# A change to a kernel

A Trainium2 kernel in raw Bass for eight cores. Each change is traced through the code before it is run; then its result is given, and at the end why.

## The inputs

From the reference program:

~~~python
kernel_name = 'mk_sandwich_d1_jaxref_1024_862c37'
def setup_inputs(seed: int = 0):
    np.random.seed(seed)
    _w = jnp.asarray
    def _L0_attn_setup():
        import jax, jax.numpy as jnp
        import numpy as np
        B, T = (4, 4096)
        D_MODEL, N_HEADS = (1024, 16)
        N_SINKS, WINDOW = (4, 512)
        D_HEAD = D_MODEL // N_HEADS
        key = jax.random.key(seed)
        k1, k2, k3, k4, k5 = jax.random.split(key, 5)
        s = D_MODEL ** (-0.5)
        x = jax.random.normal(k1, (B, T, D_MODEL), dtype=jnp.float32)
        Wq = jax.random.normal(k2, (D_MODEL, D_MODEL), dtype=jnp.float32) * s
        Wk = jax.random.normal(k3, (D_MODEL, D_MODEL), dtype=jnp.float32) * s
        Wv = jax.random.normal(k4, (D_MODEL, D_MODEL), dtype=jnp.float32) * s
        Wo = jax.random.normal(k5, (D_MODEL, D_MODEL), dtype=jnp.float32) * s
        return {'x': x, 'Wq': Wq, 'Wk': Wk, 'Wv': Wv, 'Wo': Wo}
    _L0_attn_in = _L0_attn_setup()
    def _L0_ffn_setup():
        import jax, jax.numpy as jnp
        import numpy as np
        def _bitlinear(x, w_latent):
            scale = jax.lax.stop_gradient(jnp.clip(jnp.mean(jnp.abs(w_latent), axis=1, keepdims=True), 1e-05, None))
            tern = jnp.clip(jnp.round(w_latent / scale), -1.0, 1.0)
            w = w_latent + jax.lax.stop_gradient(tern - w_latent)
            return x @ (w * scale).T
        key = jax.random.key(seed)
        ks = jax.random.split(key, 6)
        dim, hidden, rank = (1024, 4096, 16)
        B, S = (4, 4096)
        x = jax.random.normal(ks[0], (B, S, dim), dtype=jnp.float32)
        w_fc = 0.02 * jax.random.normal(ks[1], (hidden, dim), dtype=jnp.float32)
        w_proj = 0.02 * jax.random.normal(ks[2], (dim, hidden), dtype=jnp.float32)
        u = 0.02 * jax.random.normal(ks[3], (hidden, rank), dtype=jnp.float32)
        v = 0.02 * jax.random.normal(ks[4], (rank, dim), dtype=jnp.float32)
        fast_b = jax.random.normal(ks[5], (rank, rank), dtype=jnp.float32)
        gate = jnp.float32(0.05)
        return {'x': x, 'fast_b': fast_b, 'w_fc': w_fc, 'w_proj': w_proj, 'u': u, 'v': v, 'gate': gate}
    _L0_ffn_in = _L0_ffn_setup()
    _d = {
        "L0_attn_x": _L0_attn_in["x"],
        "L0_attn_Wq": _L0_attn_in["Wq"],
        "L0_attn_Wk": _L0_attn_in["Wk"],
        "L0_attn_Wv": _L0_attn_in["Wv"],
        "L0_attn_Wo": _L0_attn_in["Wo"],
        "L0_ffn_fast_b": _L0_ffn_in["fast_b"],
        "L0_ffn_w_fc": _L0_ffn_in["w_fc"],
        "L0_ffn_w_proj": _L0_ffn_in["w_proj"],
        "L0_ffn_u": _L0_ffn_in["u"],
        "L0_ffn_v": _L0_ffn_in["v"],
        "L0_ffn_gate": _L0_ffn_in["gate"],
    }
    _x0 = _d["L0_attn_x"]
    _d["L0_attn_x"] = jax.random.normal(jax.random.fold_in(jax.random.key(seed), 1), (2, 16384, 1024), dtype=_x0.dtype)
    del _x0
    return _d
~~~

## The kernel

This version passes the check below. Parts that the changes do not touch are left out, as marked.

~~~python
import numpy as np
from contextlib import ExitStack
import concourse.bass as bass
import concourse.mybir as mybir
from concourse.bass_utils import run_bass_kernel_spmd
F32 = mybir.dt.float32
BF16 = mybir.dt.bfloat16
FP8 = mybir.dt.float8e4
AF = mybir.ActivationFunctionType
ALU = mybir.AluOpType
AX = mybir.AxisListType
B, T, D = 2, 16384, 1024
HF, R = 4096, 16
NH, DH, SINKS, WIN, CTX = 16, 64, 4, 512, 516
CPB = 4
ACT_TOT = 516
ACT0 = T - ACT_TOT
NACT = ACT_TOT // CPB
NIN = ACT0 // CPB
TOK = NIN + NACT
EPS = 1e-5
NEG = -1.0e9
TT = 512
NTILE = TOK // TT
NSUB = TT // 128
NI = TOK // 128
ROWB = TOK - 256
DCN = D // 128
HCN = HF // 128
OCN = D // 128
NFU = HF // 128
NPU = OCN * 4
NUNIT = NFU + NPU
GRP = 4
NSLOT = 6
AHEAD = 5
def build_nc():
    nc = bass.Bass("TRN2", target_bir_lowering=False)
    DI = lambda n, s: nc.dram_tensor(n, s, F32, kind="ExternalInput")
# ... lines 40 to 46 left out
    t_cvec = DI("cvec", [128, 8])
    t_crow = DI("crow", [1, 128])
    t_id = DI("ident", [128, 128])
    t_nid = DI("nident", [128, 128])
    t_wq = DI("wq", [2 * 128, DCN * 512])
    t_wk = DI("wk", [2 * 128, DCN * 512])
    t_wv = DI("wv", [2 * 128, DCN * 512])
# ... lines 54 to 57 left out
    t_v = DI("v", [R, D])
    t_fbT = DI("fbT", [R, R])
    t_gate = DI("gate", [R, 1])
    t_xa = nc.dram_tensor("xa", [NACT, D], F32, kind="Internal")
    t_out = nc.dram_tensor("out", [TOK, D], F32, kind="ExternalOutput")
    with ExitStack() as octx:
        sbuf = lambda n, s, dt: octx.enter_context(nc.sbuf_tensor(n, s, dt))
# ... lines 65 to 67 left out
        oscb = sbuf("oscb", [128, D], F32)
        cvec = sbuf("cvecs", [128, 8], F32)
        identb = sbuf("identb", [128, 128], BF16)
        nidentb = sbuf("nidentb", [128, 128], BF16)
        identf = sbuf("identf", [128, 128], F32)
        gfold = sbuf("gfold", [16, D], BF16)
        fcb = [octx.enter_context(nc.psum_tensor(f"fcb{i}", [128, 512], F32))
               for i in range(3)]
        pjp = octx.enter_context(nc.psum_tensor("pjp", [128, 1024], F32))
        xp = octx.enter_context(nc.psum_tensor("xp", [128, 1024], F32))
        pt = octx.enter_context(nc.psum_tensor("pt", [128, 1024], BF16))
        pjb = [pjp[:, 0:512], pjp[:, 512:1024]]
        pair = [xp, pjp]
        pbk = [fcb[0], fcb[1], fcb[2], pjb[0], pjb[1], xp[:, 0:512],
               xp[:, 512:1024]]
        ST = pbk[6]
        BC = pbk[2]
        with ExitStack() as actx:
            asb = lambda n, s, dt: actx.enter_context(nc.sbuf_tensor(n, s, dt))
# ... lines 87 to 102 left out
            AO = asb("AO", [128, DCN * NACT], F32)
# ... lines 104 to 107 left out
        with ExitStack() as bctx:
            bsb = lambda n, s, dt: bctx.enter_context(nc.sbuf_tensor(n, s, dt))
            r2 = bsb("r2", [128, HCN * TT], BF16)
            xnT = bsb("xnT", [128, DCN * TT], BF16)
            xn = [bsb(f"xn{i}", [128, D], BF16) for i in range(2)]
            rpp = [bsb(f"rpp{i}", [128, TT], F32) for i in range(2)]
            abr = [bsb(f"abr{i}", [128, 2 * D], BF16) for i in range(3)]
            absd = bsb("absd", [128, D], BF16)
            usd = bsb("usd", [128, 2 * GRP * R], BF16)
            uTs = bsb("uTs", [16, 2 * GRP * 128], BF16)
            xs = [bsb(f"xs{i}", [128, D], F32) for i in range(2)]
            stg = [bsb(f"stg{i}", [128, D], F32) for i in range(NSLOT)]
            us = bsb("us", [128, NFU * R], F32)
            vsb = bsb("vsb", [16, D], F32)
            fbTf = bsb("fbTf", [16, R], F32)
            fbTg = bsb("fbTg", [16, R], F32)
            gatef = bsb("gatef", [16, 1], F32)
            wsum = bsb("wsum", [128, NUNIT], F32)
            thr = bsb("thr", [128, NFU + OCN], F32)
            nthr = bsb("nthr", [128, NFU + OCN], F32)
# ... lines 128 to 138 left out
        negones_b = cvecb[:, 5:6]
        eps_p1 = cvec[0:1, 3:4]
        idf1 = cvec[0:1, 0:1]
        xr = stg[0:2]
        yy = stg[2:4]
        lnscr3 = v3(lnscr, 512)
        sfc3 = v3(s_fc, HF)
        us3 = v3(us, R)
        ctxn3 = v3(ctxn, CTX)
        Kt3 = v3(Kt, CTX)
        Qt3 = v3(Qt, NACT)
        xnq3 = v3(xnq, NACT)
# ... lines 151 to 157 left out
        AOA = AO[:, 0:D]
        AOB = Kt[0:1, 2064:2064 + 2 * D].bitcast(F32)
        eps_p = cvec[:, 3:4]
        P_A = lnscr[:, 0:CTX]
# ... lines 162 to 166 left out
        P_B = lnscr[0:1, 2524:2524 + CTX]
# ... lines 168 to 171 left out
        NU = 32
        LN_ACT = 9
        def big(unit):
            return pbk[unit % 2]
        def group_of(n):
            return n // GRP
        def spj_cols(n):
            q, k = divmod(n - NFU, 4)
            return s_pj[:].rearrange("p (c o) -> p c o", o=D)[
                :, 8 * k:8 * k + 8, q * 128:q * 128 + 128]
        sem = lambda n: octx.enter_context(nc.semaphore(n))
        d_in = sem("d_in")
        d_cst = sem("d_cst")
# ... lines 185 to 187 left out
        d_w = sem("d_w")
# ... lines 189 to 224 left out
        p_g = sem("p_g")
# ... lines 226 to 229 left out
        p_ut = sem("p_ut")
        a_ut = sem("a_ut")
        v_ab = sem("v_ab")
        p_un = sem("p_un")
        a_ev = sem("a_ev")
        p_osc = sem("p_osc")
        a_osc = sem("a_osc")
        p_fc = sem("p_fc")
        a_rl = sem("a_rl")
        v_r2 = sem("v_r2")
        p_pj = sem("p_pj")
# ... lines 241 to 245 left out
        v_y = sem("v_y")
# ... lines 247 to 254 left out
        def _(sync):
            for dst, src in [(cvec, t_cvec), (crow, t_crow)]:
                sync.dma_start(dst[:], src[:, :]).then_inc(d_in, 16)
            sync.dma_start(xact3, dview(t_xaT)).then_inc(d_in, 16)
            for g in range(9):
                if g > 0:
                    sync.wait_ge(l_out, g)
                sync.dma_start(
                    ctxXg3[:, :, 0:gsz[g]],
                    dview(t_ctx[:, gof[g]:gof[g] + gsz[g]])
                ).then_inc(d_ctx, 16)
            def wload(n):
                if n >= NSLOT:
                    sync.wait_ge(v_ab, n - NSLOT + 1)
                if n < NFU:
                    src = t_wfc[n * 128:(n + 1) * 128, :]
                else:
                    q, k = divmod(n - NFU, 4)
                    src = t_wpj[q * 128:(q + 1) * 128, k * D:(k + 1) * D]
                sync.dma_start(stg[n % NSLOT][:], src).then_inc(
                    d_stg[n % NSLOT], 16)
            for dst, src in [(vsb, t_v), (fbTf, t_fbT), (gatef, t_gate),
                             (identf, t_id)]:
                sync.dma_start(dst[:], src[:, :]).then_inc(d_w, 16)
            sync.dma_start(us3, t_u.rearrange("(c p) r -> p c r", p=128)
                           ).then_inc(d_w, 16)
            sync.dma_start(xs[0][:], t_x[0:128, :]).then_inc(d_xs[0], 16)
            sync.dma_start(xs[1][:], t_x[128:256, :]).then_inc(d_xs[1], 16)
            for n in range(NSLOT):
                wload(n)
            sync.dma_start(xA, t_x[TOK - 128:TOK, :]).then_inc(d_act, 16)
            sync.dma_start(xB, t_x[ROWB:ROWB + 1, :]).then_inc(d_act, 16)
            sync.wait_ge(v_att, 1)
            sync.dma_start(t_xa[0:128, :], AOA).then_inc(d_xaw, 16)
            sync.dma_start(t_xa[128:129, :], AOB).then_inc(d_xaw, 16)
            sync.wait_ge(d_xaw, 32)
            def load(dst, i, landed):
                if i == NI - 1:
                    sync.dma_start(dst[:], t_xa[0:128, :]).then_inc(landed,
                                                                    16)
                    return
                sync.dma_start(dst[:], t_x[i * 128:(i + 1) * 128, :]
                               ).then_inc(landed, 16)
                if i == NI - 2:
                    sync.wait_ge(landed, 16 * (i // 2 + 1))
                    sync.dma_start(dst[0:1, :], t_xa[128:129, :]
                                   ).then_inc(landed, 16)
            def after_norm1(i):
                if i + 2 < NI:
                    sync.wait_ge(v_xn, i + 1)
                    load(xs[i % 2], i + 2, d_xs[i % 2])
            def after_norm2(i):
                sync.wait_ge(v_out, i + 1)
                sync.dma_start(t_out[i * 128:(i + 1) * 128, :], yy[i % 2][:]
                               ).then_inc(d_out[i % 2], 16)
                if i + 2 < NI:
                    load(xr[i % 2], i + 2, d_xr[i % 2])
            after_norm1(0)
            after_norm1(1)
            for n in range(NSLOT, NUNIT):
                if n == 12:
                    after_norm1(2)
                    after_norm1(3)
                wload(n)
            sync.wait_ge(v_ab, NUNIT)
            load(xr[0], 0, d_xr[0])
            load(xr[1], 1, d_xr[1])
# ... lines 322 to 332 left out
            after_norm2(NI - 1)
            sync.wait_ge(d_out[0], 16 * (NI // 2))
            sync.wait_ge(d_out[1], 16 * (NI // 2))
        @block.gpsimd
        def _(gp):
            gp.dma_start(cvecb[:], t_cvec[:, :]).then_inc(d_cst, 16)
            gp.dma_start(identb[:], t_id[:, :]).then_inc(d_cst, 16)
            gp.dma_start(nidentb[:], t_nid[:, :]).then_inc(d_cst, 16)
            for dst, src in [(mwAs, t_mwA), (mwBs, t_mwB), (msAs, t_msA),
                             (msBs, t_msB)]:
                gp.dma_start(dst[:], src[:, :]).then_inc(d_msk, 16)
            gp.dma_start(wbuf[:], t_wk[0:128, :]).then_inc(d_wb, 16)
            gp.wait_ge(p_big, 4)
            gp.dma_start(wbuf[:], t_wk[128:256, :]).then_inc(d_wb, 16)
            gp.wait_ge(p_big, 8)
            gp.dma_start(wbuf[:], t_wq[0:128, :]).then_inc(d_wb, 16)
            gp.wait_ge(p_big, 12)
            gp.dma_start(wbuf[:], t_wq[128:256, :]).then_inc(d_wb, 16)
            gp.wait_ge(p_big, 16)
            gp.dma_start(wbuf[:], t_wv[0:128, :]).then_inc(d_wb, 16)
            gp.wait_ge(p_v, 8)
            gp.dma_start(wbuf[:], t_wv[128:256, :]).then_inc(d_wb, 16)
            gp.wait_ge(p_v, 16)
            gp.dma_start(wbuf[:], t_wo[0:128, :]).then_inc(d_wb, 16)
            gp.wait_ge(p_wo, 1)
            gp.dma_start(wbuf[:], t_wo[128:256, :]).then_inc(d_wb, 16)
        @block.tensor
        def _(te):
            def ln_stats(i, scr):
                if i > 0:
                    te.wait_ge(l_out, i)
                for dc in range(DCN):
                    mm = te.matmul(ST[0:1, 0:512], ones_b,
                                   scr[:, dc * 512:dc * 512 + 512],
                                   start=(dc == 0), stop=(dc == DCN - 1))
                mm.then_inc(l_stat, 1)
            def ln_bcast(i, W):
                te.wait_ge(l_mr, i + 1)
                te.matmul(ST[:, 0:W], crow[:], srow[0:1, 256:256 + W],
                          start=True, stop=True)
                te.matmul(ST[:, 256:256 + W], crow[:],
                          srow[0:1, 512:512 + W],
                          start=True, stop=True).then_inc(l_bc, 1)
            def att_K(u):
                if u in (0, 4):
# ... lines 378 to 387 left out
                for dci in range(DCN):
                    mm = te.matmul(
# ... lines 390 to 392 left out
                        start=(dci == 0), stop=(dci == DCN - 1))
                mm.then_inc(p_big, 1)
            def att_Q(c):
                if c in (0, 4):
# ... lines 397 to 404 left out
                for dci in range(DCN):
                    mm = te.matmul(
# ... lines 407 to 409 left out
                        start=(dci == 0), stop=(dci == DCN - 1))
                mm.then_inc(p_big, 1)
            def att_H(h):
                dc = h // 2
# ... lines 414 to 420 left out
                for kc in range(5):
                    for dci in range(DCN):
                        mm = te.matmul(
# ... lines 424 to 426 left out
                            start=(dci == 0), stop=(dci == DCN - 1))
                mm.then_inc(p_v, 1)
                if h > 0:
                    te.wait_ge(v_sA, h)
# ... lines 431 to 439 left out
                te.matmul(BC[0:1, 8:12], Qt3[pbq:pbq + 64, dc, 128:129],
                          Kt3[pbq:pbq + 64, dc, 0:4],
                          start=True, stop=True).then_inc(p_s, 1)
                te.wait_ge(v_pn, h + 1)
                if h > 0:
# ... lines 445 to 463 left out
                for kc in range(5):
                    mm = te.matmul(pbk[5][pbq:pbq + 64, roff + 128:roff + 129],
                                   Vh[0:ksz[kc], 64 * kc:64 * kc + 64],
                                   PTb[0:ksz[kc], kc:kc + 1],
                                   start=(kc == 0), stop=(kc == 4))
                mm.then_inc(p_o, 1)
            te.wait_ge(d_in, 48)
            te.wait_ge(d_cst, 48)
            te.wait_ge(v_zero, 1)
            for i in range(9):
                te.wait_ge(l_cast, i + 1)
# ... lines 475 to 488 left out
            for half in range(2):
# ... lines 490 to 496 left out
                for dci in range(DCN):
                    mm = te.matmul(pbk[2 + half][0:1, 0:512],
                                   O_s3[:, dci, 128:129], wbuf3[:, dci, :],
                                   start=(dci == 0), stop=(dci == DCN - 1))
                mm.then_inc(p_wo, 1)
            def turn(i):
                te.wait_ge(v_xn, i + 1)
                if i > 0:
                    te.wait_ge(a_xt, i)
                for dc in range(DCN):
                    tr = te.transpose(pt[:, dc * 128:dc * 128 + 128],
                                      xn[i % 2][:, dc * 128:dc * 128 + 128],
                                      identb[:])
                tr.then_inc(p_xt, 1)
            def fc(j, hc):
                n = HCN * j + hc
                if n > 2:
                    te.wait_ge(v_r2, n - 2)
                if j == 0:
                    te.wait_ge(a_ev, hc + 1)
                if j == 1 and hc in (1, 2):
                    te.wait_ge(a_osc, hc)
                for dci in range(DCN):
                    mm = te.matmul(
                        fcb[n % 3][:, 0:TT],
                        s_fc[:, dci * HF + hc * 128:dci * HF + hc * 128 + 128],
                        xnT[:, dci * TT:(dci + 1) * TT],
                        start=(dci == 0), stop=(dci == DCN - 1))
                mm.then_inc(p_fc, 1)
            def proj(i, half):
                j, s = divmod(i, NSUB)
                n = 2 * i + half
                if n > 1:
                    te.wait_ge(v_y, n - 1)
                for hc in range(HCN):
                    if s == 0 and half == 0:
                        te.wait_ge(v_r2, HCN * j + hc + 1)
                    mm = te.matmul(
                        pjb[half],
                        r2[:, hc * TT + s * 128:hc * TT + s * 128 + 128],
                        s_pj[:, hc * D + half * 512:
                             hc * D + half * 512 + 512],
                        start=(hc == 0), stop=(hc == HCN - 1))
                mm.then_inc(p_pj, 1)
            def ut(g):
                te.wait_ge(v_us, g + 1)
                if g > 0:
                    te.wait_ge(a_ut, g)
                for k in range(GRP):
                    c = ((g % 2) * GRP + k) * R
                    tr = te.transpose(pt[0:16, k * 128:k * 128 + 128],
                                      usd[:, c:c + R], identb[:])
                tr.then_inc(p_ut, 1)
            def unit(n):
                dst = pair[n % 2]
                if n > 1:
                    te.wait_ge(a_ev, n - 1)
                if n < NFU:
                    te.wait_ge(a_ut, n // GRP + 1)
                te.wait_ge(v_ab, n + 1)
                ab = abr[n % 3]
                for blk in range(DCN):
                    cols = slice(blk * 128, blk * 128 + 128)
                    if n < NFU:
                        g, k = divmod(n, GRP)
                        c = ((g % 2) * GRP + k) * 128
                        te.matmul(dst[:, cols], gfold[0:16, cols],
                                  uTs[0:16, c:c + 128],
                                  start=True, stop=False)
                    te.matmul(dst[:, cols], ab[:, cols], identb[:],
                              start=(n >= NFU), stop=False)
                    mm = te.matmul(dst[:, cols],
                                   ab[:, D + blk * 128:D + blk * 128 + 128],
                                   nidentb[:], start=False, stop=True)
                mm.then_inc(p_un, 1)
            def out_scale(q):
                if q == 0:
                    te.wait_ge(v_r2, HCN)
                te.wait_ge(v_thr, NFU // GRP + q + 1)
                te.matmul(fcb[q // 4][:, (q % 4) * 128:(q % 4) * 128 + 128],
                          thr[:, NFU + q:NFU + q + 1].broadcast_to((128, 128)),
                          identf[:], start=True, stop=True).then_inc(p_osc, 1)
            te.wait_ge(v_att, 1)
            te.wait_ge(a_fbg, 1)
            te.wait_ge(d_w, 80)
            for half in range(2):
                mm = te.matmul(pjb[half][0:16, :], fbTg[:],
                               vsb[0:16, half * 512:half * 512 + 512],
                               start=True, stop=True)
            mm.then_inc(p_g, 1)
            for i in range(NSUB):
                turn(i)
            te.wait_ge(a_xt, NSUB)
            te.wait_ge(a_g, 1)
            ut(0)
            for n in range(NUNIT):
                if n % GRP == 2 and n + 2 < NFU:
                    ut(n // GRP + 1)
                unit(n)
                if 1 <= n <= HCN:
                    fc(0, n - 1)
                if n > NFU and n % GRP == 2:
                    out_scale((n - NFU) // 4)
            te.wait_ge(a_ev, NUNIT)
            for j in range(NTILE):
                i = NSUB * j
                if j > 0:
                    te.wait_ge(a_xt, i + 4)
                    for hc in range(HCN):
                        fc(j, hc)
                for s in range(NSUB):
                    proj(i + s, 0)
                    if j + 1 < NTILE and s == 3:
                        turn(i + 7)
                    proj(i + s, 1)
# ... lines 612 to 614 left out
        def _(sc):
            own = [0]
            def settled(inst):
                own[0] += 1
                inst.then_inc(a_own, 1)
                sc.wait_ge(a_own, own[0])
            def ln_cast(i, src3, W):
                if i > 0:
                    sc.wait_ge(l_stat, i)
                sc.activation(lnscr3[:, :, 0:W], src3, AF.Copy)
                sc.activation(lnscr3[:, :, 256:256 + W], src3,
                              AF.Square).then_inc(l_cast, 1)
            def ln_rstd(i, W):
                sc.wait_ge(l_var, i + 1)
                settled(sc.activation(srow[0:1, 512:512 + W],
                                      srow[0:1, 256:256 + W], AF.Ln,
                                      bias=eps_p1))
                sc.activation(srow[0:1, 256:256 + W], srow[0:1, 512:512 + W],
                              AF.Exp, scale=-0.5).then_inc(l_rstd, 1)
            def att_K(u):
                sc.wait_ge(p_big, u + 1)
                sc.activation(Kt3[:, u, 4:516], big(u)[:, 0:512], AF.Copy)
                sc.activation(Kt3[:, u, 0:4], BC[:, 0:4],
                              AF.Copy).then_inc(a_k, 1)
            def att_Q(c):
                sc.wait_ge(p_big, 8 + c + 1)
                sc.activation(Qt3[:, c, :], big(c)[:, 0:NACT],
                              AF.Copy).then_inc(a_q, 1)
            def att_H(h):
                dc = h // 2
# ... lines 645 to 668 left out
                sc.activation(PTb[0:SINKS, 0:1], pt[0:SINKS, 640:641],
                              AF.Copy).then_inc(a_pt, 1)
                if h % 2 == 1:
                    sc.wait_ge(p_o, h + 1)
                    sc.activation(O_s3[:, dc, :],
                                  pbk[5][:, 130 * (dc % 2):
                                         130 * (dc % 2) + 129],
                                  AF.Copy).then_inc(a_o, 1)
            sc.wait_ge(d_in, 48)
            sc.wait_ge(v_zero, 1)
# ... lines 679 to 685 left out
            for u in range(NU):
# ... lines 687 to 690 left out
                else:
                    att_H(u - 16)
            def rstd(dst, tmp, var):
                n = var.shape[0]
                settled(sc.activation(tmp, var, AF.Ln, bias=eps_p[0:n, :]))
                return sc.activation(dst, tmp, AF.Exp, scale=-0.5)
# ... lines 697 to 700 left out
            def rstd1(i):
                sc.wait_ge(v_x1, i + 1)
                rstd(rs1[:, i:i + 1], lv1[:, i:i + 1],
                     mv1[:, 2 * i + 1:2 * i + 2]).then_inc(a_x1, 1)
            def rstd2(i):
                sc.wait_ge(v_y2, i + 1)
                rstd(rs2[:, i:i + 1], lv2[:, i:i + 1],
                     mv2[:, 2 * i + 1:2 * i + 2]).then_inc(a_y2, 1)
            def turned(i):
                s = i % NSUB
                sc.wait_ge(p_xt, i + 1)
                sc.activation(xnT3[:, :, s * 128:s * 128 + 128],
                              pt[:].rearrange("p (c t) -> p c t", t=128),
                              AF.Copy).then_inc(a_xt, 1)
            def relu(j, hc):
                n = HCN * j + hc
                if n > 1:
                    sc.wait_ge(v_r2, n - 1)
                sc.wait_ge(p_fc, n + 1)
                sc.activation(rpp[n % 2][:], fcb[n % 3][:, 0:TT], AF.Relu,
                              scale=hsc2[:, hc:hc + 1]).then_inc(a_rl, 1)
            def abssum(n):
                sc.wait_ge(d_stg[n % NSLOT], 16 * (n // NSLOT + 1))
                if n > 0:
                    sc.wait_ge(a_abs, n)
                sc.activation(absd[:], stg[n % NSLOT][:], AF.Abs,
                              accum_out=wsum[:, n:n + 1]).then_inc(a_abs, 1)
            def evac(n):
                sc.wait_ge(p_un, n + 1)
                src = pair[n % 2][:].rearrange("p (c t) -> p c t", t=128)
                dst = (sfc3[:, :, n * 128:n * 128 + 128] if n < NFU else
                       spj_cols(n))
                if n < NFU:
                    sc.activation(dst, src, AF.Copy).then_inc(a_ev, 1)
                else:
                    sc.activation(dst, src, AF.Copy,
                                  saturate=False).then_inc(a_ev, 1)
            def ut_copy(g):
                if g > 1:
                    sc.wait_ge(p_un, GRP * (g - 1))
                sc.wait_ge(p_ut, g + 1)
                sc.activation(uTs[0:16, (g % 2) * 512:(g % 2) * 512 + 512],
                              pt[0:16, 0:512], AF.Copy).then_inc(a_ut, 1)
            sc.wait_ge(v_att, 1)
            sc.wait_ge(d_w, 80)
            sc.activation(fbTg[:], fbTf[:], AF.Copy,
                          scale=gatef[0:16, 0:1]).then_inc(a_fbg, 1)
            for i in range(NSUB):
                rstd1(i)
                abssum(i)
            sc.wait_ge(p_g, 1)
            sc.activation(gfold[:], pjp[0:16, :], AF.Copy,
                          scale=0.5).then_inc(a_g, 1)
            for i in range(NSUB):
                turned(i)
            abssum(4)
            ut_copy(0)
            for n in range(NUNIT):
                if n + AHEAD < NUNIT:
                    abssum(n + AHEAD)
                if n % GRP == 2 and n + 2 < NFU:
                    ut_copy(n // GRP + 1)
                evac(n)
                if 1 <= n <= HCN:
                    relu(0, n - 1)
            for half in range(2):
                sc.wait_ge(p_osc, 4 * half + 4)
                sc.activation(oscb[:, half * 512:half * 512 + 512],
                              fcb[half][:, 0:512], AF.Copy,
                              scale=8.0).then_inc(a_osc, 1)
            for j in range(NTILE):
                i = NSUB * j
                more = j + 1 < NTILE
# ... lines 774 to 795 left out
        def _(ve):
            own = [0]
            def settled(inst):
                own[0] += 1
                inst.then_inc(v_own, 1)
                ve.wait_ge(v_own, own[0])
            def ln_rows(i, W):
# ... lines 803 to 813 left out
                ve.tensor_mul(srow[0:1, 512:512 + W], srow[0:1, 0:W],
                              srow[0:1, 256:256 + W]).then_inc(l_mr, 1)
            def bcast(lo, W):
                return ST[:, lo:lo + W].unsqueeze(1).broadcast_to(
                    (128, DCN, W))
            def ln_mul(i, t3, src3, W):
                ve.wait_ge(l_bc, i + 1)
                settled(ve.tensor_tensor(t3, src3, bcast(0, W), ALU.mult))
            def ln_sub(t3, dst3, W):
                ve.tensor_tensor(dst3, t3, bcast(256, W),
                                 ALU.subtract).then_inc(l_out, 1)
            def att_H(h):
                if h == 0:
# ... lines 827 to 860 left out
            for i in range(9):
                W = gsz[i]
# ... lines 863 to 898 left out
            def norm1(i):
                ve.wait_ge(d_xs[i % 2], 16 * (i // 2 + 1)
                           + (16 if i == NI - 2 else 0))
                ve.bn_stats(st6[:, 0:6], xs[i % 2][:, 0:512])
                settled(ve.bn_stats(st6[:, 6:12], xs[i % 2][:, 512:1024]))
                ve.bn_aggr(mv1[:, 2 * i:2 * i + 2], st6[:]).then_inc(v_x1, 1)
                ve.wait_ge(a_x1, i + 1)
                if i > 1:
                    ve.wait_ge(p_xt, i - 1)
                ve.tensor_scalar(xn[i % 2][:], xs[i % 2][:],
                                 mv1[:, 2 * i:2 * i + 1], rs1[:, i:i + 1],
                                 ALU.subtract, ALU.mult).then_inc(v_xn, 1)
            def scaled(i):
                if i > 1:
                    ve.wait_ge(d_out[i % 2], 16 * (i // 2))
                for half in range(2):
                    n = 2 * i + half
                    cols = slice(512 * half, 512 * half + 512)
                    ve.wait_ge(p_pj, n + 1)
                    ve.tensor_tensor(yy[i % 2][:, cols], pjb[half],
                                     oscb[:, cols], ALU.mult).then_inc(v_y, 1)
                    ve.wait_ge(v_y, n + 1)
                    ve.bn_stats(st6[:, 6 * half:6 * half + 6],
                                yy[i % 2][:, cols]).then_inc(v_st, 1)
            def stats2(i):
                ve.wait_ge(v_st, 2 * i + 2)
                ve.bn_aggr(mv2[:, 2 * i:2 * i + 2], st6[:]).then_inc(v_y2, 1)
            def norm2(i):
                ve.wait_ge(a_y2, i + 1)
                settled(ve.tensor_scalar(yy[i % 2][:], yy[i % 2][:],
                                         mv2[:, 2 * i:2 * i + 1],
                                         rs2[:, i:i + 1],
                                         ALU.subtract, ALU.mult))
            def plus_x(i):
                ve.wait_ge(d_xr[i % 2], 16 * (i // 2 + 1)
                           + (16 if i == NI - 2 else 0))
                ve.tensor_tensor(yy[i % 2][:], yy[i % 2][:], xr[i % 2][:],
                                 ALU.add).then_inc(v_out, 1)
            def square(j, hc):
                n = HCN * j + hc
                ve.wait_ge(a_rl, n + 1)
                ve.tensor_tensor(r2[:, hc * TT:(hc + 1) * TT],
                                 fcb[n % 3][:, 0:TT], rpp[n % 2][:],
                                 ALU.mult).then_inc(v_r2, 1)
            def finish(i):
                scaled(i)
                stats2(i)
                norm2(i)
                plus_x(i)
            def group(g):
                ve.wait_ge(a_abs, GRP * g + GRP)
                c = slice(GRP * g, GRP * g + GRP)
                if g < NFU // GRP:
                    settled(ve.tensor_scalar(thr[:, c], wsum[:, c], 0.5 / D,
                                             0.5e-5, ALU.mult, ALU.max))
                    ve.tensor_scalar(nthr[:, c], thr[:, c], -1.0, None,
                                     ALU.mult)
                    ve.tensor_tensor(hsc2[:, c], thr[:, c], thr[:, c],
                                     ALU.mult).then_inc(v_thr, 1)
                    settled(ve.reciprocal(rthr[:, c], thr[:, c]))
                    if g > 1:
                        ve.wait_ge(p_ut, g - 1)
                    ve.tensor_tensor(
                        usd[:, (g % 2) * GRP * R:(g % 2 + 1) * GRP * R
                            ].rearrange("p (c r) -> p c r", r=R),
                        us3[:, c, :],
                        rthr[:, c].unsqueeze(2).broadcast_to((128, GRP, R)),
                        ALU.mult).then_inc(v_us, 1)
                else:
                    q = NFU + g - NFU // GRP
                    settled(ve.reduce_sum(thr[:, q:q + 1], wsum[:, c],
                                          axis=AX.X))
                    settled(ve.tensor_scalar(thr[:, q:q + 1], thr[:, q:q + 1],
                                             0.5 / HF, 0.5e-5, ALU.mult,
                                             ALU.max))
                    ve.tensor_scalar(nthr[:, q:q + 1], thr[:, q:q + 1], -1.0,
                                     None, ALU.mult).then_inc(v_thr, 1)
                ve.wait_ge(v_thr, g + 1)
            def cut(n):
                g = n // GRP
                if n % GRP == 0:
                    group(g)
                c = n if n < NFU else NFU + g - NFU // GRP
                if n > 2:
                    ve.wait_ge(p_un, n - 2)
                ve.tensor_scalar(abr[n % 3][:, 0:D], stg[n % NSLOT][:],
                                 thr[:, c:c + 1], None, ALU.is_gt)
                ve.tensor_scalar(abr[n % 3][:, D:2 * D], stg[n % NSLOT][:],
                                 nthr[:, c:c + 1], None,
                                 ALU.is_lt).then_inc(v_ab, 1)
            ve.wait_ge(d_xaw, 32)
            ve.wait_ge(d_w, 80)
            for i in range(NSUB):
                norm1(i)
            cut(0)
            cut(1)
            for n in range(NUNIT):
                if n + 2 < NUNIT:
                    cut(n + 2)
                if 1 <= n <= HCN:
                    square(0, n - 1)
            ve.wait_ge(a_osc, 2)
            for j in range(NTILE):
                i = NSUB * j
# ... lines 1003 to 1026 left out
def _stage_inputs(L0_attn_x, Wq, Wk, Wv, Wo, fast_b, w_fc, w_proj, u, v, gate):
    x = np.ascontiguousarray(np.asarray(L0_attn_x, dtype=np.float32))
    def _stw(W):
        W = np.asarray(W, np.float32)
        return np.ascontiguousarray(
            W.reshape(DCN, 128, 2, 512).transpose(2, 1, 0, 3).reshape(
                256, DCN * 512))
    shared = {
# ... lines 1035 to 1044 left out
        "cvec": np.tile(np.array([[1.0, 0.5, -0.5, EPS, 2.0, -1.0, 0, 0]],
                                 np.float32), (128, 1)),
        "crow": np.ones((1, 128), np.float32),
        "ident": np.eye(128, dtype=np.float32),
        "nident": -np.eye(128, dtype=np.float32),
    }
    in_maps = []
    for core in range(8):
# ... lines 1053 to 1081 left out
    for core in range(8):
        beta, i = divmod(core, CPB)
        oc = np.asarray(res.results[core]["out"])
        lo, hi = NIN * i, ACT0 + NACT * i
# ... lines 1086 to 1091 left out
~~~

## The check

Each version is built for the chip and then run in the instruction-level simulator with its race detector on. The run must end, and the outputs must be finite and agree with the reference within bounds. A version can fail by a data race, a semaphore race, a deadlock, NaN or inf, wrong values, a read of memory that it has not written, or a refusal by the build. The simulator fills memory that was never written with NaN and refuses most reads of bytes that still belong to an earlier tile.

## Change 1, to the kernel above

~~~diff
--- before.py
+++ after.py
@@ -32,8 +32,8 @@
 NPU = OCN * 4
 NUNIT = NFU + NPU
 GRP = 4
-NSLOT = 6
-AHEAD = 5
+NSLOT = 7
+AHEAD = 6
 def build_nc():
     nc = bass.Bass("TRN2", target_bir_lowering=False)
     DI = lambda n, s: nc.dram_tensor(n, s, F32, kind="ExternalInput")
@@ -47,7 +47,6 @@
     t_cvec = DI("cvec", [128, 8])
     t_crow = DI("crow", [1, 128])
     t_id = DI("ident", [128, 128])
-    t_nid = DI("nident", [128, 128])
     t_wq = DI("wq", [2 * 128, DCN * 512])
     t_wk = DI("wk", [2 * 128, DCN * 512])
     t_wv = DI("wv", [2 * 128, DCN * 512])
@@ -68,7 +67,6 @@
         oscb = sbuf("oscb", [128, D], F32)
         cvec = sbuf("cvecs", [128, 8], F32)
         identb = sbuf("identb", [128, 128], BF16)
-        nidentb = sbuf("nidentb", [128, 128], BF16)
         identf = sbuf("identf", [128, 128], F32)
         gfold = sbuf("gfold", [16, D], BF16)
         fcb = [octx.enter_context(nc.psum_tensor(f"fcb{i}", [128, 512], F32))
@@ -77,7 +75,8 @@
         xp = octx.enter_context(nc.psum_tensor("xp", [128, 1024], F32))
         pt = octx.enter_context(nc.psum_tensor("pt", [128, 1024], BF16))
         pjb = [pjp[:, 0:512], pjp[:, 512:1024]]
-        pair = [xp, pjp]
+        held = [fcb[0][:], fcb[1][:], xp[:, 0:512], xp[:, 512:1024]]
+        tbank = [b.bitcast(BF16) for b in pjb]
         pbk = [fcb[0], fcb[1], fcb[2], pjb[0], pjb[1], xp[:, 0:512],
                xp[:, 512:1024]]
         ST = pbk[6]
@@ -111,14 +110,14 @@
             xnT = bsb("xnT", [128, DCN * TT], BF16)
             xn = [bsb(f"xn{i}", [128, D], BF16) for i in range(2)]
             rpp = [bsb(f"rpp{i}", [128, TT], F32) for i in range(2)]
-            abr = [bsb(f"abr{i}", [128, 2 * D], BF16) for i in range(3)]
+            below = [bsb(f"below{i}", [128, D], BF16) for i in range(2)]
+            tern = [bsb(f"tern{i}", [128, D], BF16) for i in range(3)]
             absd = bsb("absd", [128, D], BF16)
             usd = bsb("usd", [128, 2 * GRP * R], BF16)
             uTs = bsb("uTs", [16, 2 * GRP * 128], BF16)
             xs = [bsb(f"xs{i}", [128, D], F32) for i in range(2)]
             stg = [bsb(f"stg{i}", [128, D], F32) for i in range(NSLOT)]
             us = bsb("us", [128, NFU * R], F32)
-            vsb = bsb("vsb", [16, D], F32)
             fbTf = bsb("fbTf", [16, R], F32)
             fbTg = bsb("fbTg", [16, R], F32)
             gatef = bsb("gatef", [16, 1], F32)
@@ -139,6 +138,7 @@
         negones_b = cvecb[:, 5:6]
         eps_p1 = cvec[0:1, 3:4]
         idf1 = cvec[0:1, 0:1]
+        vsb = stg[NSLOT - 1][0:16, :]
         xr = stg[0:2]
         yy = stg[2:4]
         lnscr3 = v3(lnscr, 512)
@@ -230,7 +230,10 @@
         p_ut = sem("p_ut")
         a_ut = sem("a_ut")
         v_ab = sem("v_ab")
+        p_lr = sem("p_lr")
+        v_lr = sem("v_lr")
         p_un = sem("p_un")
+        p_early = sem("p_early")
         a_ev = sem("a_ev")
         p_osc = sem("p_osc")
         a_osc = sem("a_osc")
@@ -273,14 +276,14 @@
                     src = t_wpj[q * 128:(q + 1) * 128, k * D:(k + 1) * D]
                 sync.dma_start(stg[n % NSLOT][:], src).then_inc(
                     d_stg[n % NSLOT], 16)
-            for dst, src in [(vsb, t_v), (fbTf, t_fbT), (gatef, t_gate),
-                             (identf, t_id)]:
+            sync.dma_start(vsb, t_v[:, :]).then_inc(d_w, 16)
+            for dst, src in [(fbTf, t_fbT), (gatef, t_gate), (identf, t_id)]:
                 sync.dma_start(dst[:], src[:, :]).then_inc(d_w, 16)
             sync.dma_start(us3, t_u.rearrange("(c p) r -> p c r", p=128)
                            ).then_inc(d_w, 16)
             sync.dma_start(xs[0][:], t_x[0:128, :]).then_inc(d_xs[0], 16)
             sync.dma_start(xs[1][:], t_x[128:256, :]).then_inc(d_xs[1], 16)
-            for n in range(NSLOT):
+            for n in range(NSLOT - 1):
                 wload(n)
             sync.dma_start(xA, t_x[TOK - 128:TOK, :]).then_inc(d_act, 16)
             sync.dma_start(xB, t_x[ROWB:ROWB + 1, :]).then_inc(d_act, 16)
@@ -311,7 +314,8 @@
                     load(xr[i % 2], i + 2, d_xr[i % 2])
             after_norm1(0)
             after_norm1(1)
-            for n in range(NSLOT, NUNIT):
+            sync.wait_ge(p_g, 1)
+            for n in range(NSLOT - 1, NUNIT):
                 if n == 12:
                     after_norm1(2)
                     after_norm1(3)
@@ -337,7 +341,6 @@
         def _(gp):
             gp.dma_start(cvecb[:], t_cvec[:, :]).then_inc(d_cst, 16)
             gp.dma_start(identb[:], t_id[:, :]).then_inc(d_cst, 16)
-            gp.dma_start(nidentb[:], t_nid[:, :]).then_inc(d_cst, 16)
             for dst, src in [(mwAs, t_mwA), (mwBs, t_mwB), (msAs, t_msA),
                              (msBs, t_msB)]:
                 gp.dma_start(dst[:], src[:, :]).then_inc(d_msk, 16)
@@ -468,7 +471,7 @@
                                    start=(kc == 0), stop=(kc == 4))
                 mm.then_inc(p_o, 1)
             te.wait_ge(d_in, 48)
-            te.wait_ge(d_cst, 48)
+            te.wait_ge(d_cst, 32)
             te.wait_ge(v_zero, 1)
             for i in range(9):
                 te.wait_ge(l_cast, i + 1)
@@ -514,8 +517,8 @@
                     te.wait_ge(v_r2, n - 2)
                 if j == 0:
                     te.wait_ge(a_ev, hc + 1)
-                if j == 1 and hc in (1, 2):
-                    te.wait_ge(a_osc, hc)
+                if j == 1 and hc < 3:
+                    te.wait_ge((a_osc, v_y, v_y)[hc], (2, 1, 3)[hc])
                 for dci in range(DCN):
                     mm = te.matmul(
                         fcb[n % 3][:, 0:TT],
@@ -523,21 +526,27 @@
                         xnT[:, dci * TT:(dci + 1) * TT],
                         start=(dci == 0), stop=(dci == DCN - 1))
                 mm.then_inc(p_fc, 1)
-            def proj(i, half):
+            def proj_part(i, half, lo, hi, dst):
                 j, s = divmod(i, NSUB)
-                n = 2 * i + half
-                if n > 1:
-                    te.wait_ge(v_y, n - 1)
-                for hc in range(HCN):
+                for hc in range(lo, hi):
                     if s == 0 and half == 0:
                         te.wait_ge(v_r2, HCN * j + hc + 1)
                     mm = te.matmul(
-                        pjb[half],
+                        dst,
                         r2[:, hc * TT + s * 128:hc * TT + s * 128 + 128],
                         s_pj[:, hc * D + half * 512:
                              hc * D + half * 512 + 512],
                         start=(hc == 0), stop=(hc == HCN - 1))
-                mm.then_inc(p_pj, 1)
+                return mm
+            def proj(i, half):
+                n = 2 * i + half
+                if i < NSUB:
+                    if i > 1:
+                        te.wait_ge(v_y, n - 3)
+                    proj_part(i, 1, 0, HCN, pjb[i % 2]).then_inc(p_pj, 2)
+                    return
+                te.wait_ge(v_y, n - 1)
+                proj_part(i, half, 0, HCN, pjb[half]).then_inc(p_pj, 1)
             def ut(g):
                 te.wait_ge(v_us, g + 1)
                 if g > 0:
@@ -547,33 +556,33 @@
                     tr = te.transpose(pt[0:16, k * 128:k * 128 + 128],
                                       usd[:, c:c + R], identb[:])
                 tr.then_inc(p_ut, 1)
+            def low_rank(n):
+                g, k = divmod(n, GRP)
+                c = ((g % 2) * GRP + k) * 128
+                te.wait_ge(a_ut, g + 1)
+                for half in range(2):
+                    if n > 0:
+                        te.wait_ge(v_lr, 2 * (n - 1) + half + 1)
+                    te.matmul(xp[:, half * 512:half * 512 + 512],
+                              uTs[0:16, c:c + 128],
+                              gfold[0:16, half * 512:half * 512 + 512],
+                              start=True, stop=True).then_inc(p_lr, 1)
             def unit(n):
-                dst = pair[n % 2]
                 if n > 1:
                     te.wait_ge(a_ev, n - 1)
-                if n < NFU:
-                    te.wait_ge(a_ut, n // GRP + 1)
                 te.wait_ge(v_ab, n + 1)
-                ab = abr[n % 3]
                 for blk in range(DCN):
                     cols = slice(blk * 128, blk * 128 + 128)
-                    if n < NFU:
-                        g, k = divmod(n, GRP)
-                        c = ((g % 2) * GRP + k) * 128
-                        te.matmul(dst[:, cols], gfold[0:16, cols],
-                                  uTs[0:16, c:c + 128],
-                                  start=True, stop=False)
-                    te.matmul(dst[:, cols], ab[:, cols], identb[:],
-                              start=(n >= NFU), stop=False)
-                    mm = te.matmul(dst[:, cols],
-                                   ab[:, D + blk * 128:D + blk * 128 + 128],
-                                   nidentb[:], start=False, stop=True)
+                    mm = te.transpose(tbank[n % 2][:, cols],
+                                      tern[n % 3][:, cols], identb[:])
                 mm.then_inc(p_un, 1)
             def out_scale(q):
                 if q == 0:
                     te.wait_ge(v_r2, HCN)
+                if q == 4:
+                    te.wait_ge(a_osc, 1)
                 te.wait_ge(v_thr, NFU // GRP + q + 1)
-                te.matmul(fcb[q // 4][:, (q % 4) * 128:(q % 4) * 128 + 128],
+                te.matmul(fcb[2][:, (q % 4) * 128:(q % 4) * 128 + 128],
                           thr[:, NFU + q:NFU + q + 1].broadcast_to((128, 128)),
                           identf[:], start=True, stop=True).then_inc(p_osc, 1)
             te.wait_ge(v_att, 1)
@@ -581,7 +590,7 @@
             te.wait_ge(d_w, 80)
             for half in range(2):
                 mm = te.matmul(pjb[half][0:16, :], fbTg[:],
-                               vsb[0:16, half * 512:half * 512 + 512],
+                               vsb[:, half * 512:half * 512 + 512],
                                start=True, stop=True)
             mm.then_inc(p_g, 1)
             for i in range(NSUB):
@@ -589,14 +598,27 @@
             te.wait_ge(a_xt, NSUB)
             te.wait_ge(a_g, 1)
             ut(0)
+            low_rank(0)
+            low_rank(1)
+            low_rank(2)
             for n in range(NUNIT):
-                if n % GRP == 2 and n + 2 < NFU:
+                if n % GRP == 1 and n + 3 < NFU:
                     ut(n // GRP + 1)
                 unit(n)
                 if 1 <= n <= HCN:
                     fc(0, n - 1)
+                if n + 3 < NFU:
+                    low_rank(n + 3)
                 if n > NFU and n % GRP == 2:
                     out_scale((n - NFU) // 4)
+                if n >= NFU + 16:
+                    m = n - NFU - 16
+                    if m == 0:
+                        te.wait_ge(a_ev, NFU + 16)
+                    mm = proj_part(m // 4, 0, m % 4 * 8, m % 4 * 8 + 8,
+                                   held[m // 4])
+                    if m % 4 == 3:
+                        mm.then_inc(p_early, 1)
             te.wait_ge(a_ev, NUNIT)
             for j in range(NTILE):
                 i = NSUB * j
@@ -605,7 +627,8 @@
                     for hc in range(HCN):
                         fc(j, hc)
                 for s in range(NSUB):
-                    proj(i + s, 0)
+                    if j > 0:
+                        proj(i + s, 0)
                     if j + 1 < NTILE and s == 3:
                         turn(i + 7)
                     proj(i + s, 1)
@@ -727,7 +750,7 @@
                               accum_out=wsum[:, n:n + 1]).then_inc(a_abs, 1)
             def evac(n):
                 sc.wait_ge(p_un, n + 1)
-                src = pair[n % 2][:].rearrange("p (c t) -> p c t", t=128)
+                src = tbank[n % 2].rearrange("p (c t) -> p c t", t=128)
                 dst = (sfc3[:, :, n * 128:n * 128 + 128] if n < NFU else
                        spj_cols(n))
                 if n < NFU:
@@ -735,9 +758,14 @@
                 else:
                     sc.activation(dst, src, AF.Copy,
                                   saturate=False).then_inc(a_ev, 1)
+            def out_scale(half):
+                sc.wait_ge(p_osc, 4 * half + 4)
+                sc.activation(oscb[:, half * 512:half * 512 + 512],
+                              fcb[2][:, 0:512], AF.Copy,
+                              scale=8.0).then_inc(a_osc, 1)
             def ut_copy(g):
                 if g > 1:
-                    sc.wait_ge(p_un, GRP * (g - 1))
+                    sc.wait_ge(p_lr, 2 * GRP * (g - 1))
                 sc.wait_ge(p_ut, g + 1)
                 sc.activation(uTs[0:16, (g % 2) * 512:(g % 2) * 512 + 512],
                               pt[0:16, 0:512], AF.Copy).then_inc(a_ut, 1)
@@ -754,20 +782,19 @@
             for i in range(NSUB):
                 turned(i)
             abssum(4)
+            abssum(5)
             ut_copy(0)
             for n in range(NUNIT):
                 if n + AHEAD < NUNIT:
                     abssum(n + AHEAD)
-                if n % GRP == 2 and n + 2 < NFU:
+                if n % GRP == 1 and n + 3 < NFU:
                     ut_copy(n // GRP + 1)
                 evac(n)
+                if n == NFU + 15:
+                    out_scale(0)
                 if 1 <= n <= HCN:
                     relu(0, n - 1)
-            for half in range(2):
-                sc.wait_ge(p_osc, 4 * half + 4)
-                sc.activation(oscb[:, half * 512:half * 512 + 512],
-                              fcb[half][:, 0:512], AF.Copy,
-                              scale=8.0).then_inc(a_osc, 1)
+            out_scale(1)
             for j in range(NTILE):
                 i = NSUB * j
                 more = j + 1 < NTILE
@@ -914,8 +941,16 @@
                 for half in range(2):
                     n = 2 * i + half
                     cols = slice(512 * half, 512 * half + 512)
-                    ve.wait_ge(p_pj, n + 1)
-                    ve.tensor_tensor(yy[i % 2][:, cols], pjb[half],
+                    if i < NSUB:
+                        src = held[i] if half == 0 else pjb[i % 2]
+                        if half == 0:
+                            ve.wait_ge(p_early, i + 1)
+                        else:
+                            ve.wait_ge(p_pj, n + 1)
+                    else:
+                        src = pjb[half]
+                        ve.wait_ge(p_pj, n + 1)
+                    ve.tensor_tensor(yy[i % 2][:, cols], src,
                                      oscb[:, cols], ALU.mult).then_inc(v_y, 1)
                     ve.wait_ge(v_y, n + 1)
                     ve.bn_stats(st6[:, 6 * half:6 * half + 6],
@@ -976,25 +1011,41 @@
                 ve.wait_ge(v_thr, g + 1)
             def cut(n):
                 g = n // GRP
-                if n % GRP == 0:
+                if n % GRP == 0 and n >= NFU:
                     group(g)
                 c = n if n < NFU else NFU + g - NFU // GRP
                 if n > 2:
                     ve.wait_ge(p_un, n - 2)
-                ve.tensor_scalar(abr[n % 3][:, 0:D], stg[n % NSLOT][:],
-                                 thr[:, c:c + 1], None, ALU.is_gt)
-                ve.tensor_scalar(abr[n % 3][:, D:2 * D], stg[n % NSLOT][:],
-                                 nthr[:, c:c + 1], None,
-                                 ALU.is_lt).then_inc(v_ab, 1)
+                if n > 1:
+                    ve.wait_ge(v_ab, n - 1)
+                if n < NFU:
+                    for half in range(2):
+                        cols = slice(half * 512, half * 512 + 512)
+                        ve.wait_ge(p_lr, 2 * n + half + 1)
+                        ve.scalar_tensor_tensor(
+                            below[n % 2][:, cols], stg[n % NSLOT][:, cols],
+                            nthr[:, c:c + 1], xp[:, cols], ALU.is_lt,
+                            ALU.subtract).then_inc(v_lr, 1)
+                    ve.wait_ge(v_lr, 2 * n + 2)
+                else:
+                    settled(ve.tensor_scalar(below[n % 2][:], stg[n % NSLOT][:],
+                                             nthr[:, c:c + 1], None,
+                                             ALU.is_lt))
+                ve.scalar_tensor_tensor(tern[n % 3][:], stg[n % NSLOT][:],
+                                        thr[:, c:c + 1], below[n % 2][:], ALU.is_gt,
+                                        ALU.subtract).then_inc(v_ab, 1)
             ve.wait_ge(d_xaw, 32)
             ve.wait_ge(d_w, 80)
             for i in range(NSUB):
                 norm1(i)
+            group(0)
             cut(0)
             cut(1)
             for n in range(NUNIT):
                 if n + 2 < NUNIT:
                     cut(n + 2)
+                if n % GRP == 1 and n + 3 < NFU:
+                    group(n // GRP + 1)
                 if 1 <= n <= HCN:
                     square(0, n - 1)
             ve.wait_ge(a_osc, 2)
@@ -1046,7 +1097,6 @@
                                  np.float32), (128, 1)),
         "crow": np.ones((1, 128), np.float32),
         "ident": np.eye(128, dtype=np.float32),
-        "nident": -np.eye(128, dtype=np.float32),
     }
     in_maps = []
     for core in range(8):
~~~

### Trace

1. Hunks in order.
- Constants: `NSLOT` 6→7, `AHEAD` 5→6.
- `t_nid`, `nidentb` and its DMA go; `d_cst` 48→32 in PE.
- `pair` goes; `held` = fcb0, fcb1, xp low, xp high; `tbank` = the two pjp banks seen as BF16.
- `abr` becomes `below` (2) and `tern` (3); `vsb` becomes a view of `stg[6]`.
- New semaphores `p_lr`, `v_lr`, `p_early`.
- Sync: first loads 0..5, a `p_g` wait, then loads 6..63.
- PE: `fc` waits, `proj_part`/`proj`, `low_rank`, `unit` by transpose, `out_scale` all in fcb2, early projection.
- ACT: `evac` source, `out_scale`, `ut_copy` wait, `abssum(5)`.
- DVE: `scaled` sources, `group` placement, `cut`.

2. Values. Before, a unit summed gfoldᵀ·uT + gt − lt. Now `below` = (w < nthr) − xp, and `tern` = (w > thr) − below = gt − lt + lowrank. `low_rank` gives uTsᵀ[128×16]·gfold[16×512], hidden rows by D columns, the orientation of `stg`; the transpose restores the old layout. Where lt=1, rounding 1−lr to BF16 and negating equals the old single rounding. For n ≥ 32 `below` is lt alone. The values agree.

3. Operand legality. The first `scalar_tensor_tensor` has one PSUM tensor (xp) and one SBUF tensor; the Trainium skill's PSUM page allows VectorE one PSUM tensor input. All operands start at partition 0, so the two-SBUF-input form does not cross quadrants. The transpose writes BF16 from BF16, 1024×2 B = one 2 KiB bank, in even aligned runs. It never accumulates, so cleared bits do not matter. `low_rank` writes 512 fp32, one bank.

4. Is `vsb` safe in slot 6? Its DMA counts in `d_w` (vsb, fbTf, gatef, identf, us = 80). PE waits 80, multiplies, increments `p_g`; sync waits `p_g` 1 before `wload(6)`. PE's path to `p_g` needs only `v_att`, `a_fbg`, `d_w`. Sync stands first at `v_xn` 1 and 2, served by norm1(0), norm1(1), rstd1 and abssum(0), whose slot was loaded earlier. No cycle. ACT's `abssum(6)` comes at n=0, after `wload(6)` becomes possible.

5. Slot reuse: `wload(7)` waits `v_ab` 1, i.e. `cut(0)` complete; ACT's read of it is covered because group(0) waited `a_abs` 4. wload(63) waits `v_ab` 57 = cut(56). Same slot, right count.

6. The xp handshake, first trips. PE `low_rank(0)`: `p_lr` 1, 2. `cut(0)` waits 1, 2 and gives `v_lr` 1, 2. `low_rank(1)` waits 1, 2; `cut(1)` gives 3, 4; `low_rank(2)` waits 3, 4. Then unit(0) waits `v_ab` 1, present. `low_rank(3)` waits 5, 6 from `cut(2)`, which needs only `p_lr` 6. `cut(3)` needs `p_un` 1 and `p_lr` 8, both given at PE n=0. The halves are separate banks, so a write of one beside a read of the other does not collide.

7. Does group placement deadlock? DVE n=1: cut(3), group(1), which waits `a_abs` 8. ACT n=1 does abssum(7) before `ut_copy(1)`; wload(7) is free. PE n=1 `ut(1)` waits `v_us` 2, then ACT copies, then `low_rank(4)` waits `a_ut` 2. Middle, n=13: group(4) waits `a_abs` 20, from abssum(19) at ACT n=13; wload(19) waits `v_ab` 13, cut(12). cut(15) needs `p_un` 13 and `p_lr` 32, both from PE n=12. square(0,11) at DVE n=12 needs relu(11) at ACT n=12, served by PE n=12. Last: n=25 gives group 7; cut(32) calls group(8), `a_abs` 36 from ACT n=29. No cycle.

8. Rings. `uTs`: `ut_copy(g)` waits `p_lr` 8(g−1), exactly the last half of low_rank(4g−5), the last reader of that half of uTs. `usd`: `p_ut` g−1 holds. `tern[n%3]`: `p_un` n−2 is unit(n−3). `below[n%2]`: `v_ab` n−1 is cut(n−2). RAW on `below`: `v_lr` 2n+2 or `settled`. `tbank[n%2]`: `a_ev` n−1 is evac(n−2); the gfold read of pjp is closed by `a_g` 1.

9. fcb2. `out_scale(0)` at n=34 waits `v_r2` 32, so square and relu have left all fcb banks. q=4 at n=50 waits `a_osc` 1; ACT issues out_scale(0) after evac(47), needing `p_osc` 4 from PE n=46. out_scale(7) is at n=62, and the last ACT copy waits `p_osc` 8. ACT's stop at n=47 does not block PE before n=48, since its evac(47) precedes it.

10. Early projection. At n=48 PE waits `a_ev` 48, so units 32..47 (q=0..3, columns 0..511, all 32 hc) are in `s_pj`. m=0..15 gives s=m//4 and hc in eights, start at hc 0, stop at 31, each s in its own bank: interleaving with out_scale or transposes cannot clear its bits. fcb0/fcb1 were freed by `v_r2` 32. xp was freed since `v_ab` 32 follows `v_lr` 64 in DVE. Evacuations now write columns ≥512, disjoint from the reads.

11. Main loop j=0. proj(i,1) into `pjb[i%2]`; i=2 waits `v_y` 2 = scaled(0) half 1; i=3 waits 4. The increment by 2 makes `p_pj` 2i+2 and `scaled` waits n+1 = 2i+2. Is an increment of 2 legal? The Trainium skill's overview says compute semaphores increment by 1. Whether the builder refuses 2 is not printed; this is an open risk. i=4: `v_y` 7 covers pjb[0] (scaled(2) half 1 = 6); n=9 waits 8, scaled(3) half 1. Right.

12. fc(1,·): n=32 is fcb2, waits `a_osc` 2; n=33 is fcb0, `v_y` 1 = scaled(0) half 0; n=34 is fcb1, `v_y` 3 = scaled(1) half 0. xp is not written again. r2 is rewritten only after relu(1), after fc(1), which PE issues after every j=0 projection.

13. Space. abr 12288 → 10240 B, vsb −4096, stg +4096, nidentb −256: the total falls. But `xs` and `stg` start 2048 B lower relative to the attention buffers, which they may overlay, and both are loaded before `v_att`. Most of the attention sizes (lines 87 to 102 and 104 to 107) are left out, so this cannot be settled. Whether another `d_cst` wait of 48 or the `d_stg` list length stands in left-out lines is also unseen.

14. Weighing. No printed line leads to a fault. The riskiest new access is `held[0]` in fcb0 being overwritten by fc(1,1), closed by `te.wait_ge((a_osc, v_y, v_y)[hc], (2, 1, 3)[hc])`. What remains is the unseen overlay and the increment of 2. The forecast is a pass.

Verdict before the run: it passes the check (chance of passing: 77 in 100).

### Result

The version passed the check. It also gave the right result on a Trainium2 chip.

## Why change 1 passed

A near version failed with a data race:

~~~text
RaceCondition: Single-core race (core 0)
WRITE(cutw) without proper synchronization with prior op READ(cutw) which is DVE instruction #331, but this WRITE is only synchronized with DVE instructions through #330.
Prior Instruction I-10264 : DVE TensorScalarPtr out=[dt.bfloat16@tern0_set:[[1024, 128], [1, 1024]]] in=[dt.float32@stg0_set:[[1024, 128], [1, 1024]], dt.float32@thr_set:[[40, 128], [1, 1]], dt.float32@cutw_set:[[1024, 128], [1, 1024]]] op0=AluOpType.is_gt reverse0=False op1=AluOpType.subtract reverse1=False apply_transpose=False is_tensor_scalar_addr=False is_scalar_tensor_tensor=True is_tensor_tensor_scan=False negate_second_output=False  update:S[v_ab]++1
[cut]
~~~

From that version to this one (the hunks that bear on the fault; 8 others are left out):

~~~diff
--- before.py
+++ after.py
@@ -111,5 +111,5 @@
             xn = [bsb(f"xn{i}", [128, D], BF16) for i in range(2)]
             rpp = [bsb(f"rpp{i}", [128, TT], F32) for i in range(2)]
-            cutw = bsb("cutw", [128, D], F32)
+            below = [bsb(f"below{i}", [128, D], BF16) for i in range(2)]
             tern = [bsb(f"tern{i}", [128, D], BF16) for i in range(3)]
             absd = bsb("absd", [128, D], BF16)
@@ -145,5 +145,4 @@
         sfc3 = v3(s_fc, HF)
         us3 = v3(us, R)
-        cutb = cutw[:, 0:D // 2].bitcast(BF16)
         ctxn3 = v3(ctxn, CTX)
         Kt3 = v3(Kt, CTX)
@@ -1016,4 +1017,6 @@
                 if n > 2:
                     ve.wait_ge(p_un, n - 2)
+                if n > 1:
+                    ve.wait_ge(v_ab, n - 1)
                 if n < NFU:
                     for half in range(2):
@@ -1021,16 +1024,14 @@
                         ve.wait_ge(p_lr, 2 * n + half + 1)
                         ve.scalar_tensor_tensor(
-                            cutw[:, cols], stg[n % NSLOT][:, cols],
+                            below[n % 2][:, cols], stg[n % NSLOT][:, cols],
                             nthr[:, c:c + 1], xp[:, cols], ALU.is_lt,
                             ALU.subtract).then_inc(v_lr, 1)
                     ve.wait_ge(v_lr, 2 * n + 2)
-                    below = cutw[:]
                 else:
-                    settled(ve.tensor_scalar(cutb, stg[n % NSLOT][:],
+                    settled(ve.tensor_scalar(below[n % 2][:], stg[n % NSLOT][:],
                                              nthr[:, c:c + 1], None,
                                              ALU.is_lt))
-                    below = cutb
                 ve.scalar_tensor_tensor(tern[n % 3][:], stg[n % NSLOT][:],
-                                        thr[:, c:c + 1], below, ALU.is_gt,
+                                        thr[:, c:c + 1], below[n % 2][:], ALU.is_gt,
                                         ALU.subtract).then_inc(v_ab, 1)
             ve.wait_ge(d_xaw, 32)
~~~

The easiest place to break was the scratch between the two passes of `cut`. The last `scalar_tensor_tensor` of `cut(n)` reads `below[n % 2]`, and a later cut on the same engine overwrites it. With two buffers the next writer is `cut(n+2)`, whose `ve.wait_ge(v_ab, n - 1)` requires the increment of exactly that read: `cut(2)` waits for `v_ab` 1, from `cut(0)`.

The near version had one `cutw` and no such wait. Its message names a read of `cutw` into `tern0` that updates `v_ab`, DVE #331, and a later write synchronised only through #330. That writer is likely the first half of the next cut. `ve.wait_ge(v_lr, 2 * n + 2)` covers the two half writes, not the read after them. The `p_lr` wait adds nothing here: `low_rank` waits on `v_lr`, which counts the half writes, and on `a_ut`, which for that next cut goes back to a `group` issued before the read.

The deciding rule comes from the message: a same-engine overwrite on VectorE needs a wait or an explicit drain that covers the earlier read. The Trainium skill's VectorE page says only that DRAIN does not make a same-engine read-after-write safe; it does not state this overwrite case. The near version on a chip: not run. This version ran correctly on one.

The trace in hindsight. The forecast was right. Step 8 decided it: "`below[n%2]`: `v_ab` n−1 is cut(n−2)", the wait the near version lacked. Step 14 ranked `held[0]` riskiest instead; its closing wait, `v_y` 1, recounts correctly.

Step 6 is false in "cut(2), which needs only `p_lr` 6": `cut(2)` also waits for `v_ab` 1. `cut(0)` has issued that increment earlier, so no cycle follows.

Step 2's "The values agree" is too strong. Where w > thr, the low-rank term is first rounded to BF16 in `below` and the sum is rounded again in `tern`, while the old code added it in fp32 PSUM. The outputs agreed within the bounds of the check.

Step 11 left the `p_pj` increment of 2 open; the build, simulator and chip accepted it. Step 13 rested on left-out sizes and waits: the overlay of the attention buffers, other `d_cst` waits and the length of `d_stg`. The pass shows no fault there.

To carry over. When an engine's two-pass step goes through a reused scratch buffer, check that the wait before the next overwrite covers the last read of that scratch, not merely the writes that filled it.
